# A change to a kernel

A Trainium2 kernel in Tile. Each change is traced through the code before it is run; then its result is given, and at the end why.

## The kernel

This version passes the check below. Parts that the changes do not touch are left out, as marked.

~~~python
from contextlib import ExitStack
import concourse.bass as bass
import concourse.tile as tile
from concourse import mybir
from concourse.bass import ds
from concourse._compat import with_exitstack
from concourse.masks import make_identity
F32 = mybir.dt.float32
BF16 = mybir.dt.bfloat16
F16 = mybir.dt.float16
I32 = mybir.dt.int32
AF = mybir.ActivationFunctionType
OP = mybir.AluOpType
AX = mybir.AxisListType
ENG = mybir.EngineType
P = 128
EPS = 1e-5
class _Kernel:
    def __init__(self, ctx, tc, a, out):
        self.ctx, self.tc, self.nc, self.a, self.out = ctx, tc, tc.nc, a, out
        self.N, self.D = a["x"].shape
        self.E = a["src"].shape[0]
        self.NT = -(-self.N // P)
        self.NP = self.NT * P
        self.EC = -(-self.E // P)
# ... lines 26 to 28 left out
        self.NS = self.EC // self.SC
        assert self.EC == self.NS * self.SC
        most = self.SC * P + self.NT * (self.CH - 1)
        self.NK = -(-most // (P * self.CH)) * self.CH
        pad = self.NS * (self.CH - 1)
# ... lines 34 to 44 left out
        self.main = ctx.enter_context(tc.tile_pool(name="main", bufs=1))
        self.work = ctx.enter_context(tc.tile_pool(name="work", bufs=2))
        self.psum = ctx.enter_context(
            tc.tile_pool(name="psum", bufs=1, space=bass.MemoryType.PSUM)
        )
        self.dram = ctx.enter_context(
            tc.tile_pool(name="dram", bufs=1, space=bass.MemoryType.DRAM)
# ... lines 52 to 54 left out
    def ps_b(self, name):
        return self.psum.tile([P, 512], F32, tag="B", name=name, bufs=4)
    def row_bcast(self, dst, src, n, offset=0):
        ap = bass.AP(tensor=src.tensor, offset=src.offset + offset, ap=[[0, P], [1, n]])
        self.nc.sync.dma_start(dst, ap)
    def load_values(self, row, engine, most):
        loads, values = self.nc.values_load_multi_w_load_instructions(
            row, engines=[engine], min_val=0, max_val=most,
# ... lines 63 to 67 left out
    def constants(self):
        nc, c = self.nc, self.main
        self.ident = c.tile([P, P], F32, name="ident")
        make_identity(nc, self.ident)
        self.ones = c.tile([P, P], F32, name="ones")
        nc.vector.memset(self.ones, 1.0)
        self.before = c.tile([P, P], F32, name="before")
        nc.gpsimd.affine_select(
            out=self.before, in_=self.ones, compare_op=OP.is_ge, fill=0.0, base=-1,
            pattern=[[1, P]], channel_multiplier=-1,
# ... lines 78 to 82 left out
        nc.gpsimd.iota(iota_i, pattern=[[1, 512]], base=0, channel_multiplier=0)
        self.iota = c.tile([P, 512], F32, name="iota")
        nc.vector.tensor_copy(self.iota, iota_i)
        part_i = self.work.tile([P, 1], I32, name="part_i", bufs=1)
        nc.gpsimd.iota(part_i, pattern=[[1, 1]], base=0, channel_multiplier=1)
# ... lines 88 to 92 left out
        nc.gpsimd.affine_select(
            out=self.norow, in_=self.ones[:, 0:1], compare_op=OP.is_ge, fill=0.0,
            base=-(self.N - (self.NT - 1) * P), pattern=[[1, 1]], channel_multiplier=1,
        )
    def load_x(self):
        nc, NT = self.nc, self.NT
# ... lines 99 to 113 left out
    def norm_tiles(self, xn, t0, t1):
# ... lines 115 to 123 left out
        for t in range(t0, t1):
            nc.vector.tensor_scalar(
                xn[:, t, :], self.x[:, t, :], mv[:, t, 0:1], rs[:, t : t + 1],
                op0=OP.subtract, op1=OP.mult,
            )
    def transposed(self, src, n, name, evac=None):
        nc, c = self.nc, n // P
        pt = self.ps_b(f"ps_{name}")
        for i in range(c):
            nc.tensor.transpose(pt[:, i * P : (i + 1) * P], src[:, i * P : (i + 1) * P], self.ident)
        dst = self.work.tile([P, c, P], F32, tag=f"T{c}", name=name, bufs=3)
        (evac or nc.scalar.copy)(dst.rearrange("p c q -> p (c q)"), pt[:, :n])
        return dst
    def ranked(self, pool, key, nb, cols, tiles, name):
        nc = self.nc
        cum = pool.tile([P, nb, cols], F32, name=f"{name}_cum")
        cnt = pool.tile([P, nb], F32, name=f"{name}_cnt")
        for b in range(nb):
            nc.vector.tensor_tensor_scan(
                cum[:, b, :], self.ones_row[:, :cols], key(b), 0.0, op0=OP.mult, op1=OP.add
            )
        nc.vector.tensor_copy(cnt, cum[:, :, cols - 1])
        ps = self.ps_b(f"{name}_ps")
        nc.tensor.matmul(ps[:, :nb], self.before, cnt, start=True, stop=True)
        ps2 = self.ps_b(f"{name}_ps2")
        nc.tensor.matmul(ps2[:, :nb], self.ones, cnt, start=True, stop=True)
        n_i = pool.tile([P, nb], I32, name=f"{name}_ni")
        nc.vector.tensor_scalar(n_i, ps2[:, :nb], float(P - 1), None, op0=OP.add)
# ... lines 152 to 155 left out
        nc.vector.tensor_tensor_scan(
            end, self.ones_row[:, :nb], n_f, 0.0, op0=OP.mult, op1=OP.add
        )
        base = pool.tile([P, nb], F32, name=f"{name}_base")
        nc.vector.tensor_sub(base, end, n_f)
        nc.vector.tensor_scalar(base, base, float(P), -1.0, op0=OP.mult, op1=OP.add)
        nc.vector.tensor_add(base, base, ps[:, :nb])
        for b in range(nb):
            nc.scalar.activation(
                cum[:, b, :], cum[:, b, :], AF.Identity, bias=base[:, b : b + 1]
            )
        bk = pool.tile([1, tiles], F32, name=f"{name}_bk")
        nc.vector.memset(bk, 0.0)
        for b in range(nb - 1):
            nc.vector.scalar_tensor_tensor(
                bk, self.iota[0:1, :tiles], end[0:1, b : b + 1], bk, op0=OP.is_ge, op1=OP.add
            )
        return cum, bk
# ... lines 174 to 180 stand in the diff
                dst[done : done + n, :],
                src[done * EC : (done + n) * EC].rearrange("(p t) -> p t", t=EC),
            )
            done += n
        if rest:
            nc.sync.dma_start(
                dst[rows : rows + 1, :rest], src[rows * EC : self.E].rearrange("(p t) -> p t", p=1)
            )
    def sort_constants(self, c):
        nc, EC, NT = self.nc, self.EC, self.NT
        NS, C, NK = self.NS, self.SC, self.NK
        def row(name, pattern, n, dt, base=0, mult=0):
            i = rows.tile([P, n], I32, tag="row_i", name=f"{name}_i", bufs=1)
            nc.gpsimd.iota(i, pattern=pattern, base=base, channel_multiplier=mult)
# ... lines 195 to 197 left out
        J, KC = self.SJ, NK // self.CH
        with self.tc.tile_pool(name="rows", bufs=1) as rows:
            num_p = row("num_p", [[1, P], [0, J]], P * J, F16)
            num_k = row("num_k", [[1, NK], [0, J]], NK * J, F16)
            self.chunk_no = row("chunk_no", [[0, NS], [P, KC], [1, 1]], NS * KC, F32, mult=1)
            self.tile_no = row("tile_no", [[P, 4], [1, 1]], 4, F32, mult=1)
            self.start_no = row("start_no", [[self.tiles[0] * P // self.CH, NT]], NT, F32)
        self.room = c.tile([P, NT], F32, name="room")
        nc.vector.memset(self.room, float(self.tiles[0] * P // self.CH))
        nc.vector.memset(self.room[:, NT - 1 :], float(self.tiles[-1] * P // self.CH))
        self.num_p = num_p.rearrange("p (r j) -> p r j", j=J)
        self.num_k = num_k.rearrange("p (r j) -> p r j", j=J)
        def starts(name, n, step):
            t = c.tile([P, n], F32, name=name)
            nc.gpsimd.memset(t, 1.0)
            nc.gpsimd.memset(t.rearrange("p (a b) -> p a b", b=step)[:, :, 0:1], 0.0)
            return t
        self.at_block = starts("at_block", EC, C)
        self.at_bs = starts("at_bs", NT * NS, NS)
        self.at_sb = starts("at_sb", NT * NS, NT)
        self.before_h = c.tile([P, P], BF16, name="before_h")
        nc.vector.tensor_copy(self.before_h, self.before)
        self.ones_h = c.tile([P, P], BF16, name="ones_h")
        nc.vector.memset(self.ones_h, 1.0)
        self.ident_h = self.main.tile([P, P], F16, name="ident_h")
        nc.vector.tensor_copy(self.ident_h, self.ident)
    def edge_table(self, name, V):
        nc, CH, n = self.nc, self.CH, self.MT + self.OT
        trash = self.NS * P * (self.NK // CH)
        tab = self.dram.tile([n * P // CH + trash, CH * V], F16, name=f"{name}_tab")
        with self.tc.tile_pool(name=f"{name}_init", bufs=1) as pool:
            z = pool.tile([P, P * V], F16, name=f"{name}_z")
            nc.gpsimd.memset(z, 0.0)
            rows = tab[: n * P // CH, :].rearrange("(k a) c -> k (a c)", a=P // CH)
            for k in range(0, n, P):
                m = min(P, n - k)
                nc.sync.dma_start(rows[k : k + m, :], z[:m, :])
        return tab
    def zero_sums(self, name, W):
        nc = self.nc
        sums = self.dram.tile([self.NT, P, W], F32, name=name)
        with self.tc.tile_pool(name=f"{name}_init", bufs=1) as pool:
# ... lines 240 to 244 left out
        return sums
    def sort_edges(self, pool, rp, name, seg, other, value, bits, tab, help, roomy):
        nc, tc, EC, NT, MT, OT = self.nc, self.tc, self.EC, self.NT, self.MT, self.OT
        NS, C, NK, CH, J = self.NS, self.SC, self.NK, self.CH, self.SJ
        KC, PT = NK // CH, P // CH
        assert CH == 8 and PT == 16
        V = tab.shape[1] // CH
        st = {}
# ... lines 253 to 259 stand in the diff
            oth_i = tmp(I32, "oth")
            self.load_edges(oth_i, other, 0, help)
            val = tmp(F32 if bits else I32, "val")
            self.load_edges(val, value, 0, help)
            yield
            vi = val.bitcast(I32) if bits else val
            bi = tmp(I32)
            nc.vector.tensor_scalar(bi, seg_i, 7, None, op0=OP.logical_shift_right)
# ... lines 268 to 273 stand in the diff
            nc.vector.tensor_scalar(dig[:, 1, :], part, 1.0, None, op0=OP.add)
            nc.vector.tensor_scalar(dig[:, 0, :], oth_i, -float(self.half), None, op0=OP.add)
            if bits:
                for i, (sh, m) in enumerate(((0, 2047), (11, 2047), (22, 1023))):
                    v = tmp(I32)
                    nc.vector.tensor_scalar(
                        v, vi, sh, m, op0=OP.logical_shift_right, op1=OP.bitwise_and
                    )
                    nc.scalar.copy(dig[:, 2 + i, :], v)
            else:
                nc.scalar.copy(dig[:, 2, :], vi)
            st.update(dig=dig)
            yield
        def places():
# ... lines 288 to 295 stand in the diff
                    eng = nc.vector if b % 3 == 0 else help
                    eng.tensor_scalar(hot[:, b - b0, :], bf, float(b), None, op0=OP.is_equal)
                    if b % 6 == 5:
                        yield
                hv = hot.rearrange("p b (s t) -> p b s t", t=C)
                for w, ps in ((self.ones_h, tot), (self.before_h, pre)):
                    for t in range(C):
                        nc.tensor.matmul(
                            ps[:, b0 * NS : (b0 + m) * NS].rearrange("p (b s) -> p b s", s=NS),
                            w, hv[:, :m, :, t], start=(t == 0), stop=(t == C - 1),
                        )
                    yield
            def small(nm, k=n, dt=F32):
                return tl([P, k], dt, nm)
            def bs(t):
                return t.rearrange("p (b s) -> p b s", s=NS)
# ... lines 312 to 314 left out
            nc.vector.tensor_scalar(ni, tot[:, :n], float(CH - 1), None, op0=OP.add)
# ... lines 316 to 320 left out
            nc.vector.tensor_tensor_scan(gend, self.at_bs, nf, 0.0, op0=OP.mult, op1=OP.add)
            nc.vector.tensor_tensor_scan(lend, self.at_sb, nf2, 0.0, op0=OP.mult, op1=OP.add)
            over = small("over", NT)
            nc.vector.tensor_sub(over, bs(gend)[:, :, NS - 1], self.room)
            ti = small("ti", NT, I32)
            nc.vector.tensor_scalar(ti, over, 0.0, float(PT - 1), op0=OP.max, op1=OP.add)
# ... lines 327 to 329 left out
            nc.vector.tensor_tensor_scan(
                tend, self.ones_row[:, :NT], tf, 0.0, op0=OP.mult, op1=OP.add
            )
            lst, dst = small("lst"), small("dst")
            nc.vector.tensor_sub(lst, lend, nf2)
            base = small("base")
            nc.vector.scalar_tensor_tensor(
                bs(base), sb(lst).rearrange("p s b -> p b s"), float(CH), bs(pre[:, :n]),
                op0=OP.mult, op1=OP.add,
# ... lines 339 to 361 stand in the diff
                over, tf, float(PT), self.room, op0=OP.mult, op1=OP.subtract
            )
            nc.vector.scalar_tensor_tensor(
                over, over, float(MT * PT), self.start_no, op0=OP.add, op1=OP.subtract
            )
            nc.vector.tensor_tensor(
                sb(dst), self.start_no[:, None, :].to_broadcast([P, NS, NT]),
                bs(gend).rearrange("p b s -> p s b"), op=OP.add,
            )
            delta = tl([P, NS, NT + 1], F32, "delta")
            nc.vector.tensor_sub(delta[:, :, :NT], sb(dst), sb(lst))
            trash = (MT + OT) * PT
            for s in range(NS):
                nc.vector.memset(delta[:, s, NT : NT + 1], float(trash + s * KC * P))
            edge = tl([P, NS, 2, NT], F32, "edge")
            jump = tl([P, NS, 2, NT], F32, "jump")
            nc.vector.tensor_copy(edge[:, :, 1, :], sb(lend))
            nc.vector.tensor_tensor(
                edge[:, :, 0, :], self.room[:, None, :].to_broadcast([P, NS, NT]),
                bs(gend).rearrange("p b s -> p s b"), op=OP.subtract,
            )
            nc.vector.scalar_tensor_tensor(
                edge[:, :, 0, :], edge[:, :, 0, :], 0.0, sb(lst), op0=OP.max, op1=OP.add
            )
            nc.vector.tensor_tensor(
                edge[:, :, 0, :], edge[:, :, 0, :], sb(lend), op=OP.min
            )
            far = over[:, None, :].to_broadcast([P, NS, NT])
            nc.vector.tensor_copy(jump[:, :, 0, :], far)
            nc.vector.tensor_sub(jump[:, :, 1, :], delta[:, :, 1:], delta[:, :, :NT])
# ... lines 392 to 412 stand in the diff
                at, at, delta[:, :, 0:1].to_broadcast([P, NS, KC]), op=OP.add
            )
            to = tl([P, NS * KC], I32, "to", pool)
            nc.vector.tensor_copy(to, at.rearrange("p s k -> p (s k)"))
            nc.vector.tensor_copy(st["more"], tend[0:1, NT - 1 : NT])
            below = tl([P, 4, NT], F32, "below")
            nc.vector.tensor_tensor(
                below, self.tile_no[:, :, None].to_broadcast([P, 4, NT]),
                tend[:, None, :].to_broadcast([P, 4, NT]), op=OP.is_ge,
            )
            bk = tl([P, 4], F32, "bk")
            nc.vector.tensor_reduce(bk, below, AX.X, OP.add)
            bki = tl([P, 4], I32, "bki")
            nc.vector.tensor_scalar(bki, bk, float(NT), None, op0=OP.min)
            nc.sync.dma_start(st["buckets"].rearrange("(i p) o -> p (i o)", p=P), bki)
            li = tmp(I32)
            nc.vector.tensor_copy(li, pos)
            pi = tmp(I32)
# ... lines 431 to 433 left out
            pp = tl([P, EC], F16, "pp", pool)
            nc.scalar.copy(pp, pi)
            kh = tmp(I32)
            nc.vector.tensor_scalar(
                kh, li, 10, 3, op0=OP.logical_shift_right, op1=OP.logical_shift_left
            )
            nc.vector.tensor_scalar(li, li, CH - 1, None, op0=OP.bitwise_and)
            kp = tl([P, EC], F16, "kp", pool)
# ... lines 442 to 451 stand in the diff
                    hp, self.num_p, pp[:, None, t0 : t0 + J].to_broadcast([P, P, J]),
                    op=OP.is_equal,
                )
                hk = tl([P, NK, J], F16, "hk", mp, bufs=2)
                nc.vector.tensor_tensor(
                    hk, self.num_k, kp[:, None, t0 : t0 + J].to_broadcast([P, NK, J]),
                    op=OP.is_equal,
                )
                rec = tl([P, NK, V, J], F16, "hv", mp, bufs=3)
                nc.vector.tensor_tensor(
# ... lines 462 to 473 stand in the diff
                i = s * KC + k
                d = nc.gpsimd.indirect_dma_start(
                    out=tab, out_offset=bass.IndirectOffsetOnAxis(ap=to[:, i : i + 1], axis=0),
                    in_=out[:, k * CH * V : (k + 1) * CH * V], in_offset=None,
                )
                if sent:
                    tc.declare_no_dep(d.ins, group=f"{name}_sent", reason="other chunks")
                tc.add_to_no_dep_group(f"{name}_sent", d.ins)
                sent.append(d)
        def load():
            nb, m = self.KB, MT // self.KB
            st["idx"] = self.main.tile([P, MT], I32, tag="idx", name=f"{name}_idx")
            st["row"] = self.main.tile([P, MT], F32, tag="row", name=f"{name}_row")
            st["val"] = self.main.tile([P, MT], F32, tag="val", name=f"{name}_val")
            wide = [self.dram.tile([MT, P], BF16, name=f"{name}_w{i}") for i in range(1 + (not bits))]
            with tc.tile_pool(name=f"{name}_back", bufs=1) as bp:
# ... lines 490 to 496 stand in the diff
                            mybir.DependencyInfo(
                                mybir.DependencyClass.Sync, mybir.DependencyReason.DATA
                            ),
                            reason="sorted records",
                        )
                def turned(v):
                    pt = self.psum.tile([P, 1024], F16, tag="B", name=f"{name}_pt", bufs=4)
                    for i in range(nb):
                        nc.tensor.transpose(
                            pt[:, i * P : i * P + m], tk[:m, i, :, v], self.ident_h[:m, :m]
                        )
                    return pt[:, : nb * P].rearrange("p (i k) -> p i k", k=P)[:, :, :m]
                def kept(t):
                    return t.rearrange("p (i k) -> p i k", k=m)
                nc.vector.tensor_scalar(
                    kept(st["idx"]), turned(0), float(self.half), None, op0=OP.add
                )
                nc.vector.tensor_scalar(kept(st["row"]), turned(1), -1.0, None, op0=OP.add)
                for i, w in enumerate(wide):
                    wb = bp.tile([P, nb, P], BF16, name=f"{name}_wb{i}")
                    nc.vector.tensor_copy(wb[:m], tk[:m, :, :, 1 + i])
                    nc.sync.dma_start(w.rearrange("(i k) p -> k i p", k=m), wb[:m])
                if bits:
                    d = [bp.tile([P, MT], I32, name=f"{name}_d{v}") for v in range(3)]
                    for v in range(3):
                        nc.vector.tensor_copy(kept(d[v]), turned(2 + v))
                    self.join_bits(st["val"].bitcast(I32), d)
                else:
                    nc.vector.tensor_copy(kept(st["val"]), turned(2))
            st["wide"] = wide
            return st
        st["more"] = self.main.tile([1, 1], I32, tag="more", name=f"{name}_more")
        st["buckets"] = self.dram.tile([4 * P, 1], I32, name=f"{name}_buckets")
        st["tab"], st["V"] = tab, V
# ... lines 531 to 537 stand in the diff
            d[0], d[1], 11, d[0], op0=OP.logical_shift_left, op1=OP.bitwise_or
        )
        nc.vector.scalar_tensor_tensor(
            out, d[2], 22, d[0], op0=OP.logical_shift_left, op1=OP.bitwise_or
        )
    def parts(self, dst, src, tmp):
        nc = self.nc
        nc.vector.tensor_copy(dst[0], src)
        nc.vector.tensor_sub(tmp, src, dst[0])
        nc.vector.tensor_copy(dst[1], tmp)
        nc.vector.tensor_sub(tmp, tmp, dst[1])
        nc.vector.tensor_copy(dst[2], tmp)
    def edges_beyond(self, name, st, table, width, near, W, message, sums):
        nc, tc, V, nv = self.nc, self.tc, st["V"], near.shape[2]
        PT = P // self.CH
        more = nc.values_load(
            st["more"][0:1, 0:1], min_val=0, max_val=self.OT,
            skip_runtime_bounds_check_because="the edges are that many at most",
        )
        recs = st["tab"][self.MT * PT : (self.MT + self.OT) * PT, :].rearrange(
            "(k a) (e v) -> k (a e) v", a=PT, v=V
        )
        with tc.If(more > 0):
            with tc.tile_pool(name=f"{name}_far", bufs=1) as pool:
                def tl(nm, shape, dt=F32):
                    return pool.tile([P] + shape, dt, name=f"{name}_{nm}")
                acc = tl("acc", [self.NB, W])
                nc.vector.memset(acc, 0.0)
                with tc.For_i(0, more) as k:
                    rec = tl("rec", [V], F16)
                    nc.sync.dma_start(rec, recs[ds(k, 1)].rearrange("o p v -> p (o v)"))
# ... lines 569 to 571 left out
                    idx, row, val = tl("i", [1], I32), tl("r", [1]), tl("v", [1])
                    nc.vector.tensor_scalar(idx, rec[:, 0:1], float(self.half), None, op0=OP.add)
                    nc.vector.tensor_scalar(row, rec[:, 1:2], -1.0, None, op0=OP.add)
                    if V == 5:
                        d = tl("d", [3], I32)
                        nc.vector.tensor_copy(d, rec[:, 2:5])
                        self.join_bits(val.bitcast(I32), [d[:, i : i + 1] for i in range(3)])
                    else:
                        nc.vector.tensor_copy(val, rec[:, 2:3])
                    rows = tl("rows", [width])
                    nc.gpsimd.indirect_dma_start(
                        out=rows, out_offset=None, in_=table,
# ... lines 584 to 610 left out
    def edge_stages(self, pool, st, table, width, into, near, others, messages, W, sums, finish):
# ... lines 612 to 618 left out
        def spread(i, b):
            t = pool.tile([P, self.tiles[0] // 2, 2 * P + 8], BF16, name=f"wide{i}")
            src = st["wide"][i][self.first[b] : self.first[b] + self.tiles[b], :]
            src = src.rearrange("(o k i) p -> o k (i p)", o=1, i=2)
# ... lines 623 to 626 left out
        def gather(g, b, k, n, head, last):
            if head:
                now[b] = [spread(i, b) for i in range(len(st["wide"]))]
            rows = pool.tile([P, G, into], F32, name="rows", bufs=3)
# ... lines 631 to 637 left out
            sh = [P, n, P]
# ... lines 639 to 645 left out
            for i, (at, _) in enumerate([(self.pcol1, None)] + others):
                w = now[b][min(i, 1)][:, lo : lo + n // 2, : 2 * P]
                t = pool.tile([P, G // 2, 2 * P], BF16, name=f"hot{i}", bufs=2)
                nc.vector.tensor_scalar(t[:, : n // 2, :], w, at, None, op0=OP.is_equal)
                hots.append(t)
            return rows, oh, hots
        def message(g, b, k, n, head, last, rows, oh, hots):
            pe = self.ps_b("ps_near")
            picks = [near[:, b]] + [v for _, v in others]
# ... lines 655 to 662 left out
            own = pool.tile([P, G, nv], F32, name="near")
            nc.vector.tensor_reduce(
                own[:, :n, :],
                pe[:, : n * 3 * nv].rearrange("p (j q v) -> p j v q", q=3, v=nv), AX.X, OP.add,
            )
            return messages(k, n, rows, own, oh)
        def add(g, b, k, n, head, last, oh, msg):
            if head:
                now["sum"] = sums2[:, b % 2 * 512 : (b % 2 + 1) * 512]
            ps = now["sum"]
            for j in range(n):
                nc.tensor.matmul(
                    ps[:, :W], oh[:, j, :], msg[:, j, :],
                    start=(head and j == 0), stop=(last and j == n - 1),
                )
            if last:
# ... lines 679 to 681 left out
                nc.vector.tensor_add(acc, ps[:, :W], more)
                finish(b, acc)
        return gather, message, add
    def pipelined(self, stages, fill=()):
        groups, done = self.edge_groups(), {}
        fill = iter(fill)
        for step in range(len(groups) + len(stages) - 1):
            if step > 2:
                next(fill, None)
            for i, stage in enumerate(stages):
                g = step - i
                if 0 <= g < len(groups):
# ... lines 694 to 700 stand in the diff
        HO, C = H * O, D // P
        self.W0 = HO + H
        awl = 2 * O + 1
        small = self.main
        aw = small.tile([P, H, awl], F32, name="aw")
        self.row_bcast(aw.rearrange("p h o -> p (h o)"), a["L0_gnn_aw"], H * awl)
        self.aw = aw
        self.ab = small.tile([P, H], F32, name="ab")
        self.row_bcast(self.ab, a["L0_gnn_ab"], H)
# ... lines 710 to 716 stand in the diff
            for c in range(C):
                nc.sync.dma_start(
                    w[:, c, :HO].rearrange("p (h o) -> p h o", h=H),
                    a["L0_gnn_Ws"][:, c * P : (c + 1) * P, :].rearrange("h p o -> p h o"),
                )
            tmp = pool.tile([P, H, O], F32, name="w_tmp")
            for dst in [w[:, c, :] for c in range(C)] + [bias]:
                for i, lo in enumerate((O, 0)):
                    nc.vector.tensor_mul(
                        tmp, dst[:, :HO].rearrange("p (h o) -> p h o", h=H), aw[:, :, lo : lo + O]
                    )
# ... lines 728 to 733 stand in the diff
                f = pool.tile([P, 5, HO + 2 * H], F32, name="f0")
                n = min(5, NT - t0)
                for t in range(t0, t0 + n):
                    xt = self.transposed(xn[:, t, :], D, "x_t")
                    pf = self.ps_b("ps_f0")
# ... lines 739 to 747 stand in the diff
        nc, NT, H, O, G, MT = self.nc, self.NT, self.H, self.O, self.GRP, self.MT
        HO, W = H * O, self.W0
        def own_part(own, val, ap):
            for h in range(H):
                nc.vector.tensor_scalar(
                    ap(own, h), val, self.aw[:, h, 2 * O : 2 * O + 1],
                    self.ab[:, h : h + 1], op0=OP.mult, op1=OP.add,
                )
        def far(pool, rows, near, val, oh):
            s = pool.tile([P, H], F32, name="far_s0")
            own_part(s, val, lambda t, h: t[:, h : h + 1])
            nc.vector.tensor_add(s, s, near)
            nc.vector.tensor_add(s, s, rows[:, HO:])
            nc.vector.tensor_scalar(s, s, -1.0 / 20.0, 0.0, op0=OP.mult, op1=OP.min)
            msg = pool.tile([P, W], F32, name="far_m0")
            nc.scalar.activation(msg[:, HO:], s, AF.Exp)
            nc.vector.tensor_tensor(
                msg[:, :HO].rearrange("p (h o) -> p h o", o=O),
                rows[:, :HO].rearrange("p (h o) -> p h o", o=O),
                msg[:, HO:, None].to_broadcast([P, H, O]), op=OP.mult,
            )
            return msg
        self.edges_beyond("s0", st, self.table0, W, self.near0, W, far, self.sums0)
        with self.tc.tile_pool(name="edge0", bufs=2) as pool:
            near = pool.tile([P, NT, 3, H], BF16, name="near0p", bufs=1)
            tmp = pool.tile([P, NT, H], F32, name="near0t", bufs=1)
            self.parts([near[:, :, q, :] for q in range(3)], self.near0[:, :NT, :], tmp)
            own = pool.tile([P, MT, H], F32, name="own", bufs=1)
            own_part(own, st["val"], lambda t, h: t[:, :, h])
            def messages(k, n, rows, near, oh):
                s = pool.tile([P, G, H], F32, name="s0")
                s = s[:, :n, :]
                nc.vector.tensor_add(s, near[:, :n, :], rows[:, :n, HO:])
                nc.vector.tensor_add(s, s, own[:, k : k + n, :])
                nc.vector.tensor_scalar(s, s, -1.0 / 20.0, 0.0, op0=OP.mult, op1=OP.min)
                msg = pool.tile([P, G, W], F32, name="msg0", bufs=3)
                w = self.weights_ps[:, : n * H].rearrange("p (j h) -> p j h", h=H)
                nc.scalar.activation(w, s, AF.Exp)
                nc.scalar.activation(msg[:, :n, HO:], s, AF.Exp)
                nc.vector.tensor_tensor(
                    msg[:, :n, :HO].rearrange("p j (h o) -> p j h o", o=O),
                    rows[:, :n, :HO].rearrange("p j (h o) -> p j h o", o=O),
                    w[:, :, :, None].to_broadcast([P, n, H, O]), op=OP.mult,
                )
                return oh, msg
            def finish(b, acc):
                if b == NT - 1:
                    nc.vector.tensor_scalar(acc[:, HO:], acc[:, HO:], self.norow, None, op0=OP.add)
# ... lines 796 to 804 left out
    def gate(self, pool):
        nc, a, NT, D = self.nc, self.a, self.NT, self.D
        NE = a["L0_ffn_w1"].shape[0]
        C = D // P
# ... lines 809 to 818 left out
        def done(b):
# ... lines 820 to 822 left out
            t0, t1 = ends[i - 1] if i else 0, b + 1
# ... lines 824 to 839 left out
    def experts(self, fill):
        nc, tc, a, NT, D = self.nc, self.tc, self.a, self.NT, self.D
        NE, _, HID = a["L0_ffn_w1"].shape
        C, HC = D // P, HID // P
        RT = (2 * self.NP + NE * (P - 1)) // P
        J = self.SJ
        with tc.tile_pool(name="moe", bufs=2) as pool:
            xtab, pr = self.xtab, self.logits
            ytab = self.dram.tile([P * RT, D], F32, name="ytab")
            sh = [P, NT, NE]
            def big(name):
                return pool.tile(sh, F32, name=name, bufs=1)
            def col(name, dt=F32):
# ... lines 853 to 863 left out
            hot, top = [], []
            tmp = big("tmp")
# ... lines 866 to 904 left out
            for i in range(2):
                pos = col(f"pos{i}")
# ... lines 907 to 917 left out
            for j0 in range(0, NC, J):
                n = min(J, NC - j0)
                hp = pool.tile([P, P, J], F16, name="who_p")
# ... lines 921 to 1011 left out
    def relations_features(self):
        nc, a, NT, D = self.nc, self.a, self.NT, self.D
        C = D // P
        R = a["L1_gnn_rel_emb"].shape[0]
# ... lines 1016 to 1025 left out
        with self.tc.tile_pool(name="rel", bufs=2) as pool:
# ... lines 1027 to 1074 left out
            ps = self.ps_b("ps_rs")
# ... lines 1076 to 1083 left out
            for t0 in range(0, NT, 5):
                f = pool.tile([P, 5, D + 2], F32, name="f1")
                n = min(5, NT - t0)
                for t in range(t0, t0 + n):
                    xt = self.transposed(self.h1[:, t, :], D, "x_t")
                    pf = self.ps_b("ps_f1")
# ... lines 1090 to 1097 left out
    def relations_edges(self, st):
        nc, a, NT, D, R, G, MT = self.nc, self.a, self.NT, self.D, self.R, self.GRP, self.MT
        C = D // P
# ... lines 1101 to 1121 left out
        with self.tc.tile_pool(name="edge1", bufs=2) as pool:
            near = pool.tile([P, NT, 3, 1], BF16, name="near1p", bufs=1)
            tmp = pool.tile([P, NT, 1], F32, name="near1t", bufs=1)
# ... lines 1125 to 1128 left out
            def messages(k, n, rows, near, oh):
# ... lines 1130 to 1132 left out
                sh = [P, n, R]
# ... lines 1134 to 1169 left out
                has = pool.tile([P, 2], F32, name="has")
# ... lines 1171 to 1181 left out
    def depths(self):
        nc, a, N, NT, D = self.nc, self.a, self.N, self.NT, self.D
        HID = a["L1_ffn_w1"].shape[1]
        C, HC = D // P, HID // P
        kk = max(1, int(0.5 * N))
        kk = kk - 1 if kk > 1 else 1
        with self.tc.tile_pool(name="ffn", bufs=2) as pool:
# ... lines 1189 to 1223 left out
            after = pool.tile([P, P], F32, name="after", bufs=1)
            nc.gpsimd.affine_select(
                out=after, in_=self.ones, compare_op=OP.is_ge, fill=0.0, base=-1,
                pattern=[[-1, P]], channel_multiplier=1,
            )
            rank = pool.tile([P, NT, 4], F32, name="rank", bufs=1)
            nc.vector.memset(rank, 0.0)
            for t in range(NT):
# ... lines 1232 to 1241 left out
                nc.vector.scalar_tensor_tensor(
                    eq[:, : hi - lo], wrow[:, lo:hi], w, after[:, : hi - lo],
                    op0=OP.is_equal, op1=OP.mult, accum_out=rank[:, t, 2:3],
                )
            cf = pool.tile([P, NT], F32, name="cf", bufs=1)
            nc.vector.tensor_reduce(cf, rank, AX.X, OP.add)
            nc.vector.scalar_tensor_tensor(cf, cf, float(kk), wc, op0=OP.is_lt, op1=OP.mult)
            for t0 in range(0, NT, 4):
                nt = min(4, NT - t0)
                zt = pool.tile([P, C, 512], F32, name="zt4")
                for c in range(C):
                    pz = self.ps_b("ps_z")
                    for i in range(nt):
                        nc.tensor.transpose(
                            pz[:, i * P : (i + 1) * P], z[:, t0 + i, c * P : (c + 1) * P], self.ident
                        )
                    nc.scalar.copy(zt[:, c, : nt * P], pz[:, : nt * P])
                h = pool.tile([P, HC, 512], F32, name="h4")
                for f in range(HC):
                    ph = self.ps_b("ps_hid")
# ... lines 1262 to 1266 left out
                    nc.scalar.activation(
                        h[:, f, : nt * P], ph[:, : nt * P], AF.Gelu_apprx_tanh, bias=b1[:, f : f + 1]
                    )
                for i in range(nt):
                    t = t0 + i
                    py = self.ps_b("ps_out")
# ... lines 1273 to 1279 left out
                    nc.vector.scalar_tensor_tensor(
                        o, o, cf[:, t : t + 1], z[:, t, :], op0=OP.mult, op1=OP.add
                    )
                    nc.vector.tensor_add(o, o, self.x[:, t, :])
                    n = min(P, N - t * P)
                    nc.sync.dma_start(self.out[t * P : t * P + n, :], o[:n, :])
    def run(self):
        a = self.a
        self.constants()
        nc = self.nc
        self.ones_row = self.main.tile([P, self.EC], F32, name="ones_row")
# ... lines 1291 to 1314 stand in the diff
                        pool, rank, "s1", a["dst"], a["src"], a["edge_type_200"], False, tab1,
                        nc.vector, False,
                    )
                    self.heads_edges(st, ranking, self.gate(pool))
                with tc.tile_pool(name="move1", bufs=1) as moves:
                    self.experts([lambda f=f: f(moves) for f in steps])
        self.relations_features()
        self.relations_edges(load())
        self.depths()
@with_exitstack
def kernel_body(ctx: ExitStack, tc: tile.TileContext, a: dict, out: bass.AP):
    _Kernel(ctx, tc, a, out).run()
_INS = [
    "x", "src", "dst", "edge_type_200", "edge_weight",
# ... lines 1329 to 1358 left out
~~~

## The check

Each version is built for the chip and then run in the instruction-level simulator with its race detector on. The run must end, and the outputs must be finite and agree with the reference within bounds. A version can fail by a data race, a semaphore race, a deadlock, NaN or inf, wrong values, a read of memory that it has not written, or a refusal by the build. The simulator fills memory that was never written with NaN and refuses most reads of bytes that still belong to an earlier tile. Tile gives a tile its slot at its first write; tiles of one tag take their slots in the order in which the code first writes them, while other ready work may be reordered; a deadlock over slots is found when the kernel is built. The race detector takes semaphore waits and drains, with what follows from them, as order. Queue order serves between TensorE's matmuls and transposes, except in the row-tile case below; on another engine it does not order a compute instruction's write after an earlier compute instruction's read, whatever the distance. It also counts as data races, when nothing orders them, two engines on one PSUM bank and 32-partition quadrant, reads included; two matmuls from different row tiles of one tiling mode into one bank and quadrant; and two Pool instructions in which different Q7 cores both read or both write the same 16 partitions, the cores being counted from each operand's start partition. A wait on an engine's compute instruction covers its earlier compute instructions. Most reads of SBUF or PSUM bytes last written under another tensor's name are refused, padding included.

## Change 1, to the kernel above

~~~diff
--- before.py
+++ after.py
@@ -174,7 +174,7 @@
     def load_edges(self, dst, src, pad, engine):
         nc, EC = self.nc, self.EC
         rows, rest = divmod(self.E, EC)
-        engine.memset(dst, pad)
+        engine.memset(dst[96:, :], pad)
         done = 0
         for n in (96, rows - 96):
             nc.sync.dma_start(
@@ -253,7 +253,7 @@
         def tl(shape, dt, nm, at=rp, **kw):
             return at.tile(shape, dt, name=f"{name}_{nm}", **kw)
         def tmp(dt, nm="tmp"):
-            return rp.tile([P, EC], dt, tag="row", name=f"{name}_{nm}", bufs=16 if roomy else 7)
+            return rp.tile([P, EC], dt, tag="row", name=f"{name}_{nm}", bufs=8 if roomy else 7)
         def load_in():
             seg_i = tmp(I32, "seg")
             self.load_edges(seg_i, seg, self.NP, help)
@@ -268,6 +268,9 @@
             bf = tl([P, EC], F32, "bf")
             nc.vector.tensor_copy(bf, bi)
             st.update(bf=bf)
+            if roomy:
+                st["bt"] = tl([P, C, NS], BF16, "bt")
+                nc.vector.tensor_copy(st["bt"], bi.rearrange("p (s t) -> p t s", t=C))
             dig = tl([P, V, EC], F16, "dig", pool)
             part = tmp(I32)
             nc.vector.tensor_scalar(part, seg_i, P - 1, None, op0=OP.bitwise_and)
@@ -288,8 +291,26 @@
             bf = st["bf"]
             n = NT * NS
             pre, tot = self.ps_b(f"{name}_pre"), self.ps_b(f"{name}_tot")
-            piece = NT if roomy else -(-NT // 2)
-            for b0 in range(0, NT, piece):
+            if roomy:
+                num_b = tl([P, n], BF16, "num_b").rearrange("p (b s) -> p b s", s=NS)
+                nc.vector.tensor_copy(
+                    num_b, self.iota[:, :NT, None].to_broadcast([P, NT, NS])
+                )
+                hot = tl([P, C, n], BF16, "hot")
+                for t0 in range(0, C, J):
+                    sh = [P, J, NT, NS]
+                    nc.vector.tensor_tensor(
+                        hot[:, t0 : t0 + J, :].rearrange("p t (b s) -> p t b s", s=NS),
+                        num_b[:, None].to_broadcast(sh),
+                        st["bt"][:, t0 : t0 + J, None, :].to_broadcast(sh), op=OP.is_equal,
+                    )
+                    for w, ps in ((self.ones_h, tot), (self.before_h, pre)):
+                        for t in range(t0, t0 + J):
+                            nc.tensor.matmul(
+                                ps[:, :n], w, hot[:, t, :], start=(t == 0), stop=(t == C - 1)
+                            )
+            piece = -(-NT // 2)
+            for b0 in () if roomy else range(0, NT, piece):
                 m = min(piece, NT - b0)
                 hot = tl([P, piece, EC], BF16, "hot", bufs=1)
                 for b in range(b0, b0 + m):
@@ -339,23 +360,36 @@
             )
             nc.vector.tensor_scalar(base, base, -1.0, None, op0=OP.add)
             yield
-            pos = tl([P, EC], F32, "pos")
-            nc.vector.tensor_scalar(pos, bf, float(NT), 8191.0, op0=OP.is_ge, op1=OP.mult)
-            for b in range(NT):
-                x = tmp(F32, "x")
-                nc.vector.tensor_scalar(x, bf, float(b), None, op0=OP.is_equal)
+            def run(b, own, x):
                 xs = x.rearrange("p (s t) -> p s t", t=C)[:, :, 0]
                 nc.vector.tensor_add(xs, xs, bs(base)[:, b, :])
                 cum = tmp(F32, "cum")
                 nc.vector.tensor_tensor_scan(
                     cum, self.at_block, x, 0.0, op0=OP.mult, op1=OP.add
                 )
-                own = tmp(F32, "own")
                 nc.vector.scalar_tensor_tensor(
                     own, bf, float(b), cum, op0=OP.is_equal, op1=OP.mult
                 )
-                help.tensor_tensor(pos, pos, own, op=OP.add)
-                yield
+            if roomy:
+                pos = self.ps_b(f"{name}_pos")[:, :EC]
+                own = tmp(F32, "own")
+                nc.vector.tensor_scalar(own, bf, float(NT), 8192.0, op0=OP.is_ge, op1=OP.mult)
+                nc.tensor.matmul(pos, self.ident, own, start=True, stop=False)
+                hv = hot.rearrange("p t (b s) -> p b s t", s=NS)
+                for b in range(NT):
+                    x, own = tmp(F32, "x"), tmp(F32, "own")
+                    nc.scalar.copy(x.rearrange("p (s t) -> p s t", t=C), hv[:, b])
+                    run(b, own, x)
+                    nc.tensor.matmul(pos, self.ident, own, start=False, stop=(b == NT - 1))
+            else:
+                pos = tl([P, EC], F32, "pos")
+                nc.vector.tensor_scalar(pos, bf, float(NT), 8192.0, op0=OP.is_ge, op1=OP.mult)
+                for b in range(NT):
+                    x, own = tmp(F32, "x"), tmp(F32, "own")
+                    nc.vector.tensor_scalar(x, bf, float(b), None, op0=OP.is_equal)
+                    run(b, own, x)
+                    help.tensor_tensor(pos, pos, own, op=OP.add)
+                    yield
             nc.vector.tensor_sub(gend, gend, nf)
             nc.vector.tensor_sub(tf, tend, tf)
             nc.vector.scalar_tensor_tensor(
@@ -392,21 +426,21 @@
             nc.vector.tensor_tensor(jump[:, :, 1, :], jump[:, :, 1, :], far, op=OP.subtract)
             qv = self.chunk_no.rearrange("p (s k) -> p s k", k=KC)
             at = tl([P, NS, KC], F32, "at")
-            for s in range(NS):
-                ge = tl([P, KC, 2 * NT], F32, "ge", bufs=2)
+            few = 7 if roomy else 1
+            for s0 in range(0, NS, few):
+                m = min(few, NS - s0)
+                ge = tl([P, few, KC, 2 * NT], F32, "ge", bufs=1 if roomy else 2)[:, :m]
+                sh = [P, m, KC, 2 * NT]
+                def of_block(v):
+                    return v[:, s0 : s0 + m].rearrange("p s i b -> p s (i b)")[
+                        :, :, None, :
+                    ].to_broadcast(sh)
                 nc.vector.tensor_tensor(
-                    ge, qv[:, s, :, None].to_broadcast([P, KC, 2 * NT]),
-                    edge[:, s].rearrange("p i b -> p (i b)")[:, None, :].to_broadcast(
-                        [P, KC, 2 * NT]
-                    ), op=OP.is_ge,
-                )
-                nc.vector.tensor_tensor(
-                    ge, ge, jump[:, s].rearrange("p i b -> p (i b)")[:, None, :].to_broadcast(
-                        [P, KC, 2 * NT]
-                    ), op=OP.mult,
-                )
-                nc.vector.tensor_reduce(at[:, s, :], ge, AX.X, OP.add)
-                if s % 3 == 2:
+                    ge, qv[:, s0 : s0 + m, :, None].to_broadcast(sh), of_block(edge), op=OP.is_ge
+                )
+                nc.vector.tensor_tensor(ge, ge, of_block(jump), op=OP.mult)
+                nc.vector.tensor_reduce(at[:, s0 : s0 + m, :], ge, AX.X, OP.add)
+                if s0 % 3 == 2:
                     yield
             nc.vector.tensor_add(at, at, qv)
             nc.vector.tensor_tensor(
@@ -442,10 +476,12 @@
             nc.vector.tensor_tensor(kp, kh, li, op=OP.add)
             st.update(pp=pp, kp=kp, to=to)
         sent = []
-        def move(s, mp):
+        def move(s, mp, cols=range(0, C, J)):
             pp, kp, dig, to = st["pp"], st["kp"], st["dig"], st["to"]
-            ps = self.ps_b(f"{name}_mv")
-            for j0 in range(0, C, J):
+            if cols[0] == 0:
+                st["ps"] = self.ps_b(f"{name}_mv")
+            ps = st["ps"]
+            for j0 in cols:
                 t0 = s * C + j0
                 hp = tl([P, P, J], F16, "hp", mp, bufs=3)
                 nc.vector.tensor_tensor(
@@ -462,12 +498,15 @@
                     rec, hk[:, :, None, :].to_broadcast([P, NK, V, J]),
                     dig[:, None, :, t0 : t0 + J].to_broadcast([P, NK, V, J]), op=OP.mult,
                 )
+                col = tl([P, J, NK * V], F16, "col", mp, bufs=3)
+                nc.scalar.copy(col, rec.rearrange("p k v j -> p j (k v)"))
                 for j in range(J):
                     nc.tensor.matmul(
-                        ps[:, : NK * V], hp[:, :, j],
-                        rec[:, :, :, j].rearrange("p k v -> p (k v)"),
+                        ps[:, : NK * V], hp[:, :, j], col[:, j, :],
                         start=(j0 + j == 0), stop=(j0 + j == C - 1),
                     )
+            if cols[-1] + J < C:
+                return
             out = tl([P, NK * V], F16, "rec", mp, bufs=3)
             nc.scalar.copy(out, ps[:, : NK * V])
             for k in range(KC):
@@ -490,7 +529,8 @@
                 tk = bp.tile([P, nb, P, V], F16, name=f"{name}_tk")
                 rows = tab[: MT * PT, :].rearrange("(k a) (e v) -> k (a e) v", a=PT, v=V)
                 for i in range(nb):
-                    ld = nc.sync.dma_start(tk[:m, i], rows[i * m : (i + 1) * m])
+                    queue = nc.gpsimd if roomy else nc.sync
+                    ld = queue.dma_start(tk[:m, i], rows[i * m : (i + 1) * m])
                     for s in sent:
                         tc.add_manual_dep(
                             ld.ins, s.ins.name,
@@ -531,7 +571,12 @@
         def ranking():
             yield from load_in()
             yield from places()
-        return ranking(), [lambda mp, s=s: move(s, mp) for s in range(NS)], load
+        if roomy:
+            return ranking(), [lambda mp, s=s: move(s, mp) for s in range(NS)], load
+        halves = [range(0, C // 2, J), range(C // 2, C, J)]
+        return ranking(), [
+            lambda mp, s=s, h=h: move(s, mp, h) for s in range(NS) for h in halves
+        ], load
     def join_bits(self, out, d):
         nc = self.nc
         nc.vector.scalar_tensor_tensor(
@@ -694,7 +739,7 @@
                     done[g] = stage(g, *groups[g], *(done.pop(g, None) or ()))
         for _ in fill:
             pass
-    def heads_features(self):
+    def heads_weights(self, pool):
         nc, a, NT, D = self.nc, self.a, self.NT, self.D
         H, _, O = a["L0_gnn_Ws"].shape
         self.H, self.O = H, O
@@ -710,7 +755,7 @@
         self.table0 = self.dram.tile([self.NP, self.W0], F32, name="table0")
         self.near0 = self.main.tile([P, self.NB, H], F32, name="near0")
         nc.vector.memset(self.near0, 0.0)
-        with self.tc.tile_pool(name="feat", bufs=2) as pool:
+        if True:
             w = pool.tile([P, C, HO + 2 * H], F32, name="w_feat", bufs=1)
             bias = pool.tile([P, HO + 2 * H], F32, name="b_feat", bufs=1)
             self.row_bcast(bias[:, :HO], a["L0_gnn_bs"], HO)
@@ -728,6 +773,17 @@
                     nc.vector.tensor_reduce(
                         dst[:, HO + i * H : HO + (i + 1) * H], tmp, AX.X, OP.add
                     )
+            self.top = pool.tile([P, P], F32, name="top_row", bufs=1)
+            nc.gpsimd.affine_select(
+                out=self.top, in_=self.ones, compare_op=OP.is_ge, fill=0.0, base=0,
+                pattern=[[0, P]], channel_multiplier=-1,
+            )
+            self.w_feat = w, bias
+    def heads_features(self, pool):
+        nc, NT, D, H = self.nc, self.NT, self.D, self.H
+        HO, C = H * self.O, D // P
+        w, bias = self.w_feat
+        if True:
             xn = self.layer_norm("xn0")
             t0v = self.table0.rearrange("(t p) c -> p t c", p=P)
             for t0 in range(0, NT, 5):
@@ -739,9 +795,10 @@
                     for c in range(C):
                         nc.tensor.matmul(
                             pf[:, : HO + 2 * H], xt[:, c, :], w[:, c, :],
-                            start=(c == 0), stop=(c == C - 1),
+                            start=(c == 0), stop=False,
                         )
-                    nc.vector.tensor_add(f[:, t - t0, :], pf[:, : HO + 2 * H], bias)
+                    nc.tensor.matmul(pf[:, : HO + 2 * H], self.top, bias, start=False, stop=True)
+                    nc.scalar.copy(f[:, t - t0, :], pf[:, : HO + 2 * H])
                 nc.vector.tensor_copy(self.near0[:, t0 : t0 + n, :], f[:, :n, HO + H :])
                 nc.sync.dma_start(t0v[:, t0 : t0 + n, :], f[:, :n, : self.W0])
     def heads_edges(self, st, fill, done):
@@ -1291,24 +1348,27 @@
         nc.vector.memset(self.ones_row, 1.0)
         tab0, tab1 = self.edge_table("s0", 5), self.edge_table("s1", 3)
         tc = self.tc
-        with tc.tile_pool(name="sort_c", bufs=1) as consts:
+        with tc.tile_pool(name="sort_c", bufs=1) as consts, ExitStack() as ctx0:
             self.sort_constants(consts)
             with tc.tile_pool(name="sort0", bufs=1) as pool:
-                with tc.tile_pool(name="rank0", bufs=1) as rank:
-                    ranking, steps, load = self.sort_edges(
-                        pool, rank, "s0", a["src"], a["dst"], a["edge_weight"], True, tab0,
-                        nc.gpsimd, True,
-                    )
-                    for _ in ranking:
-                        pass
+                rank = ctx0.enter_context(tc.tile_pool(name="rank0", bufs=1))
+                moves = ctx0.enter_context(tc.tile_pool(name="move0", bufs=1))
+                feat = ctx0.enter_context(tc.tile_pool(name="feat", bufs=2))
+                ranking, steps, load = self.sort_edges(
+                    pool, rank, "s0", a["src"], a["dst"], a["edge_weight"], True, tab0,
+                    nc.gpsimd, True,
+                )
+                for _ in ranking:
+                    pass
                 self.load_x()
-                with tc.tile_pool(name="move0", bufs=1) as moves:
-                    for step in steps:
-                        step(moves)
+                self.heads_weights(feat)
+                for step in steps:
+                    step(moves)
+                st = load()
+                self.heads_features(feat)
+                ctx0.close()
                 self.sums0 = self.zero_sums("sums0", self.D + a["L0_gnn_Ws"].shape[0])
                 self.sums1 = self.zero_sums("sums1", self.D + 1 + a["L1_gnn_rel_emb"].shape[0])
-            self.heads_features()
-            st = load()
             with tc.tile_pool(name="sort1", bufs=1) as pool:
                 with tc.tile_pool(name="rank1", bufs=1) as rank:
                     ranking, steps, load = self.sort_edges(
~~~

### Trace

1. The hunks in order.
- `load_edges`: the pad memset narrows to `dst[96:, :]`, on `engine`.
- `tmp`: tag "row" of the roomy sort goes from 16 slots to 8.
- `load_in`: adds `bt`, BF16 [P, C, NS].
- `places`: the roomy branch adds `num_b` and `hot` [P, C, n], with full-width matmuls into `tot` and `pre`.
- `pos`: becomes a PSUM tile of tag B in the roomy branch, summed by fp32 identity matmuls. The sentinel goes from 8191 to 8192.
- `ge`: handles seven blocks at a time when roomy.
- `move`: takes `cols`, keeps `st["ps"]`, and adds `col`.
- `load`: reads on the gpsimd queue when roomy.
- Return: the second sort gets half steps.
- `heads_weights`/`heads_features`: split, with `top` and a bias matmul.
- `run`: `rank0`, `move0` and `feat` live together in `ctx0`.

2. Are rows 0 to 95 of `dst` written? The loop `for n in (96, rows - 96)` first loads 96 rows, so partitions 0..95 come from DMA. The memset covers 96..127, after which the second DMA and the `rest` DMA overwrite part of it. Bytes past `rest` hold the pad. No byte stays unwritten, and Tile orders the overlapping DMA after the memset.

3. Who executes that memset? In the first sort `help` is `nc.gpsimd`, so three Pool memsets ("seg", "oth", "val") now have an operand that starts at partition 96 and spans 32. The check counts cores from the operand's start: core 0 writes 96..111 and core 1 writes 112..127. For an operand that starts at 0 those groups belong to cores 6 and 7. The three memsets agree among themselves.

4. Which Pool instructions stand beside them? `starts` issues `nc.gpsimd.memset(t, 1.0)` and a strided memset for `at_block`, `at_bs` and `at_sb`, all on 128 partitions from 0. These come just before `load_in` in the code. Cores 6 and 7 write 96..127 in `at_sb`; then cores 0 and 1 write 96..127 in "seg". The tiles are different, so Tile has no byte dependency from one to the other. A slot release might make the "seg" memset wait for an earlier user of its bytes, such as the copy out of `row_i` or the DMA of `z`. Those visible users stand before the `starts` memsets and do not cover them. The Trainium skill's GPSIMD page says that consecutive Pool instructions are no barrier between Q7 cores: each core begins its next share when it has finished its own.

5. Does that amount to a race when the bytes differ? The check names two Pool instructions in which different cores "both read or both write the same 16 partitions". Since two reads of the same bytes cannot conflict as data, the clause reads as one about partitions and not bytes. Under that reading the `at_sb` and "seg" memsets are an unordered pair. In the old code the memset began at 0 and each core met only its own group.

6. Is there a second pair after them? The old roomy path put Pool arithmetic in `places`; the new one has none. The next printed compute on Pool is the `affine_select` into `top_row`, start 0, which depends on `self.ones` and its own slot. No wait for the "val" memset is printed for it either. The second sort passes `nc.vector`, so its memsets do not matter here.

7. Can 8 "row" slots deadlock? In `load_in` the printed live set is seg, oth, val, bi and part, then one `v`: at most six. In `places` each trip takes x, cum and own, and all their readers come earlier in code than later first writes. Eight suffice for the printed lines.

8. Is the `hot` indexing right? `num_b[:, None]` is [P,1,NT,NS] and `bt` gives [P,J,1,NS]; both broadcast to [P,J,NT,NS]. Trip t0=0 starts both groups at t=0; the last stops at C-1. `move` already stepped C by J without a remainder. `tot` and `pre` are different banks, so neither start flag clears the other's bits. `hv[:, b]` is [P,NS,C], which matches x.

9. Is `pos` sound in PSUM? The first matmul has `start=True`, later ones False, and only the last b has `stop`. Each edge has one nonzero term. VectorE reads it by `tensor_copy(li, pos)`, which is legal. Pre, tot and pos take three of four B slots. EC must be at most 512; the lines that fix it are left out. For the sentinel, 8192>>10 is 8, so kh=64 and kp=64, outside `num_k` if NK is at most 64; NK is not printed.

10. `ge` shapes: with s0=0 and m=7, `qv` is [P,7,KC,1] and `of_block` [P,7,1,2NT]; the last trip uses m=NS-s0. The reduction fills `at[:, s0:s0+m]`, so every block is written.

11. `move`: `col` is written by ScalarE before the matmuls and its (k v) strides merge. Half one ends at C//2 and returns; half two closes the group. This needs C//2 to be a multiple of J, which lies in left-out lines. `st["ps"]` holds one B slot between halves.

12. `top` keeps 1 where -p >= 0, only partition 0, so the product is `bias[0]`. All of `bias` is written: `:HO` by `row_bcast`, the rest by the two reductions, so no NaN meets a zero.

13. Pools: `ctx0.close()` drops feat, move0 and rank0 before sort0, last in first out. `load` keeps its manual deps on every `sent` DMA when on gpsimd. The space total cannot be formed.

14. Weighing: the arithmetic, the slots and the PSUM groups close on the printed lines, apart from sizes that are left out. The Pool memset at partition 96 beside Pool writes from partition 0 has no printed wait between. It rests on reading the check's clause by partition. The forecast is a data race on those Pool instructions, with a pass if the detector also asks for common bytes.

Verdict before the run: it fails with a data race (chance of passing: 42 in 100).

### Result

The version passed the check.

## Why change 1 passed

A near version produced NaN or inf:

~~~text
NonfiniteError: s0_val_1679 has 19 nan elements, 0.033735795454545456%
~~~

From that version to this one:

~~~diff
--- before.py
+++ after.py
@@ -373,13 +373,13 @@
             if roomy:
                 pos = self.ps_b(f"{name}_pos")[:, :EC]
-                own = tmp(F16, "own")
+                own = tmp(F32, "own")
                 nc.vector.tensor_scalar(own, bf, float(NT), 8192.0, op0=OP.is_ge, op1=OP.mult)
-                nc.tensor.matmul(pos, self.ident_h, own, start=True, stop=False)
+                nc.tensor.matmul(pos, self.ident, own, start=True, stop=False)
                 hv = hot.rearrange("p t (b s) -> p b s t", s=NS)
                 for b in range(NT):
-                    x, own = tmp(F32, "x"), tmp(F16, "own")
+                    x, own = tmp(F32, "x"), tmp(F32, "own")
                     nc.scalar.copy(x.rearrange("p (s t) -> p s t", t=C), hv[:, b])
                     run(b, own, x)
-                    nc.tensor.matmul(pos, self.ident_h, own, start=False, stop=(b == NT - 1))
+                    nc.tensor.matmul(pos, self.ident, own, start=False, stop=(b == NT - 1))
             else:
                 pos = tl([P, EC], F32, "pos")
~~~

The two versions differ only in the sum of positions in PSUM. Each trip does `nc.tensor.matmul(pos, self.ident, own, start=False, ...)`. Each edge has one nonzero term, so the result is exact if `own` holds the position exactly. `own = tmp(F32, "own")` does, since float32 holds every integer of this size.

The near version used F16 with `self.ident_h`. F16 holds every integer only to 2048; from there to 4096 it keeps even ones only, then multiples of four. That is arithmetic of the format, not a line of a skill page. The sentinel 8192.0 survives F16, but odd positions above 2048 do not.

`li` is then split by `logical_shift_right` of 10 and `CH - 1`. Rounded positions put two edges on one record, and the matmul into `ps` adds their digits. `join_bits` shifts and ORs these sums into the float's bits, where two top fields of 255 give 510, an exponent of all ones.

The message names 19 NaN elements in `s0_val_1679`; its percentage implies 56320 elements, or 440 per partition. The collision is the likely route, as the message names no edge. In the old kernel, `pos` and `own` were F32 too.

On a chip. No chip run of this version is shown, and a pass in the simulator leaves that open.

The trace in hindsight. Steps 5, 6 and 14 went wrong; the facts set down in steps 3 and 4, with the cores counted from the operand's start partition, stand. Step 5 called the `at_sb` and "seg" memsets an unordered pair, and step 6 added a second one with the `affine_select`, only because no wait between them is printed. It was assumed that the detector would report such a pair when no wait was visible. The run reported none; whether an order or the separate bytes spared it is not shown.

Step 9 visited the real place and saw that each edge has "one nonzero term", but never asked whether `own`'s type holds the term. The sentinel 8192.0, the shift by 10 and `own = tmp(F32, "own")` showed both the range and the answer. Step 14 then counted the arithmetic as closed without that test.

To carry over. When integer positions move through a matmul, compare the largest position with the last integer that the operand's type holds exactly, and check what later bit operations do with a collision.
